# A change to a kernel

A Trainium2 kernel in raw Bass. Each change is traced through the code before it is run; then its result is given, and at the end why.

## The inputs

From the reference program:

~~~python
kernel_name = 'mk_xattn_ffn_d2_seqx_r8_3b5448'
~~~

The reference program's inputs, by name, type and shape:

~~~text
x: float32 [4, 256, 512]
ctx_4096: float32 [4, 1601, 512]
L0_xattn_Wq_d: float32 [512, 64]
L0_xattn_W_qk: float32 [64, 512]
L0_xattn_Wkv_d: float32 [512, 32]
L0_xattn_Wv_u: float32 [32, 512]
L0_ffn_weight_q: int32 [512, 512]
L0_ffn_scale: float32 [512, 4]
L0_ffn_zero_point: float32 [512, 4]
L0_ffn_bias: float32 [512]
L1_xattn_Wq: float32 [1536, 512]
L1_xattn_Wk: float32 [384, 512]
L1_xattn_Wv: float32 [384, 512]
L1_xattn_Wo: float32 [512, 1536]
L1_ffn_W: float32 [512, 512]
L1_ffn_b: float32 [512]
L1_ffn_A: float32 [512, 32]
L1_ffn_Bmat: float32 [32, 512]
L1_ffn_LiMEs: float32 [8, 32]
~~~

## The kernel

This version passes the check below. Parts that the changes do not touch are left out, as marked.

~~~python
from contextlib import ExitStack
import concourse.bass as bass
from concourse import mybir
F32 = mybir.dt.float32
F32R = mybir.dt.float32r
I32 = mybir.dt.int32
ALU = mybir.AluOpType
ACT = mybir.ActivationFunctionType
AX = mybir.AxisListType.X
ds = bass.ds
P = 128
BANK = 512
B, T, D = 4, 256, 512
NC = 1601
DC = D // P
TT = T // P
# ... lines 17 to 19 left out
H1, KV1, HD1 = 16, 4, 96
# ... lines 21 to 23 left out
GC = G * T
QT = GC // P
R, NE = 32, 8
ONE = 1
# ... lines 28 to 32 left out
class Chain:
    def __init__(self, engine, sem, per, b=0):
        self.engine, self.sem, self.n = engine, sem, 0
        self.base = b * per + ONE if per else 0
    def mark(self, ins):
        self.n += 1
        ins.then_inc(self.sem, 1)
# ... lines 40 to 46 stand in the diff
    chain.mark(dve.tensor_scalar(v[:, 0:1], mv[:, 0, 1:2], EPS, None, ALU.add))
    chain.link(dve.bn_aggr(mv[:, 1, :], st[:, 1, :]))
    chain.link(dve.tensor_scalar(v[:, 1:2], mv[:, 1, 1:2], EPS, None, ALU.add))
# ... lines 50 to 55 stand in the diff
    last = None
    for i in range(TT):
        last = dve.tensor_scalar(out[:, i, :], x[:, i, :], mv[:, i, 0:1], y[:, i:i + 1], ALU.subtract, ALU.mult)
        if i < TT - 1:
            chain.link(last)
    return last
LN_STEPS = 6 + 2 + 9 + TT - 1
def build(nc, A, out):
    q_scr = nc.dram_tensor("q_scr", (B, NG, 2, HD1, GC), F32, kind="Internal").ap()
    x_scr = nc.dram_tensor("x_scr", (B, P, TT * D), F32, kind="Internal").ap()
    lt_scr = nc.dram_tensor("lt_scr", (B, P, DC * T), F32, kind="Internal").ap()
    y_scr = nc.dram_tensor("y_scr", (B, P, TT * D), F32, kind="Internal").ap()
    z_scr = nc.dram_tensor("z_scr", (B, R, T), F32, kind="Internal").ap()
    with ExitStack() as ctx:
        ident = ctx.enter_context(nc.sbuf_tensor("ident", [P, P], F32))
        ps = ctx.enter_context(nc.psum_tensor("ps", [P, 8 * BANK], F32))
        ln = {n: ctx.enter_context(nc.sbuf_tensor(f"ln_{n}", s, F32)) for n, s in
              (("st", [P, TT, 6]), ("mv", [P, TT, 2]), ("v", [P, TT]), ("t", [P, TT]), ("u", [P, TT]), ("y", [P, TT]))}
        wo_scr = nc.dram_tensor("wo_turned", (H1 // G, HD1, G * D), F32, kind="Internal").ap()
        latent_attention_and_ffn(nc, A, ident, ps, ln, q_scr, x_scr, lt_scr)
        wkvh = ctx.enter_context(nc.sbuf_tensor("wkvh", [P, DC, 2 * KV1 * HD1], F32R))
        wkvl = ctx.enter_context(nc.sbuf_tensor("wkvl", [P, DC, 2 * KV1 * HD1], F32R))
        w1T = ctx.enter_context(nc.sbuf_tensor("w1T", [P, DC, D], F32))
        h8all = ctx.enter_context(nc.sbuf_tensor("h8all", [P, B, NE], F32))
        dlall = ctx.enter_context(nc.sbuf_tensor("dlall", [P, B, NE], F32))
        turn_weights(nc, A, ident, ps, wkvh, wkvl, wo_scr, w1T)
        grouped_attention(nc, A, ident, ps, ln, q_scr, x_scr, lt_scr, y_scr, z_scr,
                          wkvh, wkvl, wo_scr, w1T, h8all, dlall)
        mixture(nc, A, ident, ps, y_scr, z_scr, h8all, dlall, out)
def latent_attention_and_ffn(nc, A, ident, ps, ln, q_scr, x_scr, lt_scr):
    NP = 4
    rows = [BANK, BANK, BANK, NC - 3 * BANK]
    KT = -(-NC // P)
# ... lines 89 to 95 left out
    with ExitStack() as ctx:
        def sb(name, shape, dt=F32):
            return ctx.enter_context(nc.sbuf_tensor(name, shape, dt))
        def sem(name):
            return ctx.enter_context(nc.semaphore(name))
        in_loop = []
        def counted(name):
            in_loop.append(sem(name))
            return in_loop[-1]
        wqn = sb("wqn", [P, H1 * HD1 // P, D])
        w0i = sb("w0i", [P, DC, D], I32)
        w0n = sb("w0n", [P, DC, D])
        w0s = sb("w0s", [P, DC, D // P])
        w0z = sb("w0z", [P, DC, D // P])
        bias0 = sb("bias0", [P, D])
# ... lines 111 to 114 left out
        w0T = sb("w0T", [P, DC, D])
        wqT = sb("wqT", [P, DC, H1 * HD1])
        xa = sb("xa", [P, TT, D])
        xah = sb("xah", [P, TT, D])
        xaT = sb("xaT", [P, DC, T])
        x = sb("x", [P, TT, D])
        xh = sb("xh", [P, TT, D])
# ... lines 122 to 139 left out
        xa_in, x_in = counted("xa_in"), counted("x_in")
# ... lines 141 to 145 left out
        xh_done, xT_tp, xT_a, xT_d = counted("xh_ready"), counted("x_turned"), counted("xT_by_act"), counted("xT_by_dve")
# ... lines 147 to 158 left out
        def bank(i, n=BANK):
            return ps[:, i * BANK:i * BANK + n]
# ... lines 161 to 169 left out
        def _(sp):
            sp.dma_start(w0i[:, :, :], A["L0_ffn_weight_q"].rearrange("(a p) i -> p a i", p=P)).then_inc(w_0, 16)
            sp.dma_start(w0s[:, :, :], A["L0_ffn_scale"].rearrange("(a p) i -> p a i", p=P)).then_inc(w_0, 16)
            sp.dma_start(w0z[:, :, :], A["L0_ffn_zero_point"].rearrange("(a p) i -> p a i", p=P)).then_inc(w_0, 16)
            sp.dma_start(wqn[:, :, :], A["L1_xattn_Wq"].rearrange("(a p) i -> p a i", p=P)).then_inc(w_q, 16)
# ... lines 175 to 177 left out
            sp.dma_start(wqd[:, :, :], A["L0_xattn_Wq_d"].rearrange("(c p) n -> p c n", p=P)).then_inc(w_small, 16)
            for r in range(3):
                sp.dma_start(wqk[:, :, r * HD0:(r + 1) * HD0],
                             A["L0_xattn_W_qk"].rearrange("l (h e) -> l h e", e=HD0)).then_inc(w_small, 16)
                sp.dma_start(wkv[:, :, r * HD0:(r + 1) * HD0],
                             A["L0_xattn_Wkv_d"].rearrange("(c p) n -> p c n", p=P)).then_inc(w_small, 16)
# ... lines 184 to 188 left out
            with sp.Fori(0, B) as b:
                for p in range(NP):
                    sp.wait_ge(ctx_tp, ONE + b * 16 + 4 * max(p - 1, 0))
                    r0 = p * BANK
                    if rows[p] == BANK:
                        src = A["ctx_4096"][ds(b, 1), r0:r0 + BANK, :].rearrange("o (a p) d -> p (o a) d", p=P)
                        sp.dma_start(cnat[:, p % 2, :, :], src).then_inc(ctx_in[p % 2], 16)
                    else:
                        src = A["ctx_4096"][ds(b, 1), r0:r0 + rows[p], :].rearrange("o p d -> p (o d)")
                        sp.dma_start(cnat[0:rows[p], p % 2, 0, :], src).then_inc(ctx_in[p % 2], 16)
                    if p in (0, 3):
                        sp.wait_ge(*((xah_done, ONE + b) if p == 0 else (x1_st, ONE + b * 32)))
                        sp.dma_start((xa if p == 0 else x)[:, :, :],
                                     A["x"][ds(b, 1), :, :].rearrange("o (t p) d -> p (o t) d", p=P))\
                            .then_inc(xa_in if p == 0 else x_in, 16)
# ... lines 204 to 207 left out
        def _(pool):
# ... lines 209 to 222 left out
        def _(pe):
            pe.wait_ge(const, 9)
            pe.wait_ge(w_deq, 1)
            for n in range(4 + 12):
# ... lines 227 to 230 left out
                for c in range(DC):
                    src = w0n[:, n, c * P:(c + 1) * P] if n < 4 else wqn[:, n - 4, c * P:(c + 1) * P]
                    tp = pe.transpose(ps[:, (n % 2) * BANK + c * P:(n % 2) * BANK + (c + 1) * P], src, ident[:, :])
                tp.then_inc(w_tp, 1)
            pe.wait_ge(w_ev, 16)
            pe.wait_ge(w_small, 16 * 12)
            def turn_ctx(e, p):
# ... lines 238 to 242 left out
                for c in range(DC):
                    for t in range(-(-rows[p] // P)):
                        m = min(P, rows[p] - t * P)
                        tp = pe.transpose(ps[:, c * BANK + t * P:c * BANK + t * P + m],
                                          cnat[0:m, p % 2, t, c * P:(c + 1) * P], ident[0:m, 0:m])
                    tp.then_inc(ctx_tp, 1)
# ... lines 249 to 258 left out
            def turn_c(e, p):
# ... lines 260 to 265 left out
                for t in range(-(-rows[p] // P)):
                    m = min(P, rows[p] - t * P)
                    tp = pe.matmul(bank(M2)[0:m, t * HD0:(t + 1) * HD0], cf[:, t * P:t * P + m],
                                   ident[0:HD0, 0:HD0], start=True, stop=True)
                tp.then_inc(cnat_tp, 1)
            def turn_rows(src, turned):
                for half in range(2):
                    for c in range(2):
                        for t in range(TT):
                            tp = pe.transpose(bank(M0 + half)[:, c * T + t * P:c * T + (t + 1) * P],
                                              src[:, t, (2 * half + c) * P:(2 * half + c + 1) * P], ident[:, :])
                    tp.then_inc(turned, 1)
# ... lines 278 to 281 left out
            def turn_x(e, k, more):
                pe.wait_ge(xh_done, ONE + e * 2 + k + 1)
# ... lines 284 to 459 left out
        def _(act):
            for n in range(0, 16, 2):
# ... lines 462 to 465 left out
                act.copy(dst, bank(0).rearrange("p (c m) -> p c m", c=DC)).then_inc(w_ev, 1)
            def turned_ctx(e, p):
                for c in (0, 2):
                    act.wait_ge(ctx_tp, ONE + e * 16 + 4 * p + c + 1)
                    act.wait_ge(c_mm, ONE + e * 4 + p)
                    act.copy(cT[:, c, 0:rows[p]], bank(c, rows[p])).then_inc(ctxT_a, 1)
            def copy_c(e, p):
# ... lines 473 to 475 left out
                act.copy(cf[:, 0:rows[p]], bank(OB)[0:HD0, 0:rows[p]]).then_inc(cf_done, 1)
            def turned_xa(e):
                act.wait_ge(xaT_tp, ONE + e * 2 + 1)
                act.wait_ge(cq_mm, ONE + e)
                act.copy(xaT[:, 0:2, :], bank(M0).rearrange("p (c m) -> p c m", c=2)).then_inc(xaT_a, 1)
            def turned_x(e, k):
# ... lines 482 to 486 left out
                act.copy(xT[:, 0:2, :], bank(M0).rearrange("p (c m) -> p c m", c=2)).then_inc(xT_a, 1)
            def copy_queries(e, hp):
                act.wait_ge(a_mm, ONE + e * 8 + hp + 1)
                act.copy(ast[0:HD1, hp * BANK:(hp + 1) * BANK], bank(M0 + hp % 2)[0:HD1, :]).then_inc(ahi, 1)
            def rows_of(e, g):
                for half in range(2):
                    act.wait_ge(row_mm, ONE + e * 8 + 2 * g + half + 1)
                    act.mul(ast[HD1:HD1 + 1, g * GC + half * BANK:g * GC + (half + 1) * BANK],
                            bank(M0 + half)[HD1:HD1 + 1, :], -1.0).then_inc(row_done, 1)
# ... lines 496 to 502 left out
            def attend(e):
                for g in range(NG):
# ... lines 505 to 515 left out
                    act.copy(osb[:, :], bank(OB)).then_inc(o_done, 1)
            def between(e, f):
# ... lines 518 to 523 left out
                if f is not None:
# ... lines 525 to 528 left out
                    act.copy(cq[:, :], bank(M2)[0:LQ, 0:T]).then_inc(cq_done, 1)
# ... lines 530 to 539 left out
                if e is not None:
                    for hp in range(8):
                        act.wait_ge(q_mm, ONE + e * 8 + hp + 1)
                        act.wait_ge(q_st[hp % 2], ONE + e * 128 + 32 * (hp // 2))
                        act.copy(qst[:, hp % 2, 0, :], bank(M0 + hp % 2)[0:HD1, :]).then_inc(qhi, 1)
# ... lines 545 to 564 left out
        def _(dve):
# ... lines 566 to 578 left out
            def turned_ctx(e, p):
                for c in (1, 3):
                    dve.wait_ge(ctx_tp, ONE + e * 16 + 4 * p + c + 1)
                    dve.wait_ge(c_mm, ONE + e * 4 + p)
                    dve.tensor_copy(cT[:, c, 0:rows[p]], bank(c, rows[p])).then_inc(ctxT_d, 1)
            def split_c(e, p):
                lo = cst[HD0:2 * HD0, p * BANK:p * BANK + rows[p]]
                dve.wait_ge(cf_done, ONE + e * 4 + p + 1)
                dve.tensor_tensor(lo, bank(OB)[HD0:2 * HD0, 0:rows[p]], lo, ALU.subtract).then_inc(cst_done, 1)
# ... lines 588 to 598 left out
            def normalise(chain, e, k):
                dve.wait_ge(xT_tp, ONE + e * 4 + 2 * k)
                layernorm(dve, chain, xh, x, ln["st"], ln["mv"], ln["v"], ln["t"], ln["u"], ln["y"])\
                    .then_inc(xh_done, 1)
# ... lines 603 to 613 left out
            def split_queries(e, hp):
                lo = ast[2 * HD0:3 * HD0, hp * BANK:(hp + 1) * BANK]
                dve.wait_ge(ahi, ONE + e * 8 + hp + 1)
                dve.tensor_tensor(lo, bank(M0 + hp % 2)[2 * HD0:3 * HD0, :], lo, ALU.subtract).then_inc(alo, 1)
# ... lines 618 to 628 left out
            def attended(chain, e, g):
                dve.wait_ge(bd_mm, ONE + e * NG + g + 1)
                if g == 0:
                    dve.wait_ge(x_in, ONE + e * 16 + 16)
# ... lines 633 to 663 left out
            def between(chain, e, f):
# ... lines 665 to 702 left out
                for hp in range(8):
# ... lines 704 to 706 left out
                    if e is not None:
                        dve.wait_ge(qhi, ONE + e * 8 + hp + 1)
                        dve.tensor_tensor(qst[:, hp % 2, 1, :], bank(M0 + hp % 2)[0:HD1, :], qst[:, hp % 2, 0, :],
                                          ALU.subtract).then_inc(qlo, 1)
# ... lines 711 to 722 left out
def turn_weights(nc, A, ident, ps, wkvh, wkvl, wo_scr, w1T):
    with ExitStack() as ctx:
        def sem(name):
            return ctx.enter_context(nc.semaphore(name))
        W = KV1 * HD1
        wk = ctx.enter_context(nc.sbuf_tensor("wk_rows", [P, 2, W // P, D], F32))
        wo = ctx.enter_context(nc.sbuf_tensor("wo_rows", [P, DC, H1 * HD1], F32))
        w1 = ctx.enter_context(nc.sbuf_tensor("w1_rows", [P, DC, D], F32))
        woT = ctx.enter_context(nc.sbuf_tensor("woT_all", [HD1, H1, D], F32))
        kv_in, w1_in, wo_in = sem("kv_rows_in"), sem("w1_rows_in"), sem("wo_rows_in")
        tp, hi, done, wo_st = sem("rows_turned"), sem("rows_hi"), sem("rows_copied"), sem("wo_stored")
        NKV = 2 * W // P
        block = ctx.enter_context(nc.Block())
        def bank(i):
            return ps[:, i * BANK:(i + 1) * BANK]
        N = NKV + DC + H1
        @block.sync
        def _(sp):
            for i, name in enumerate(("L1_xattn_Wk", "L1_xattn_Wv")):
                sp.dma_start(wk[:, i, :, :], A[name].rearrange("(a p) i -> p a i", p=P)).then_inc(kv_in, 16)
            sp.dma_start(w1[:, :, :], A["L1_ffn_W"].rearrange("(a p) i -> p a i", p=P)).then_inc(w1_in, 16)
            sp.dma_start(wo[:, :, :], A["L1_xattn_Wo"].rearrange("(a p) i -> p a i", p=P)).then_inc(wo_in, 16)
# ... lines 745 to 750 left out
        def _(pe):
            for n in range(N):
# ... lines 753 to 757 left out
                for c in range(DC):
                    if n < NKV:
                        src = wk[:, n // 3, n % 3, c * P:(c + 1) * P]
                    elif n < NKV + DC:
                        src = w1[:, n - NKV, c * P:(c + 1) * P]
                    else:
                        h = n - NKV - DC
                        src = wo[:, c, h * HD1:(h + 1) * HD1]
                    m = pe.transpose(bank(n % 2)[0:src.shape[1], c * P:(c + 1) * P], src, ident[:, :])
                m.then_inc(tp, 1)
        @block.scalar
        def _(act):
            for n in range(N):
                act.wait_ge(tp, n + 1)
                src = bank(n % 2).rearrange("p (c m) -> p c m", c=DC)
                if n < NKV:
                    act.copy(wkvh[:, :, n * P:(n + 1) * P], src).then_inc(hi, 1)
                elif n % 2:
                    act.wait_ge(done, n)
                    dst = w1T[:, :, (n - NKV) * P:(n - NKV + 1) * P] if n < NKV + DC else woT[:, n - NKV - DC, :]
                    if n >= NKV + DC:
                        src = bank(n % 2)[0:HD1, :]
                    act.copy(dst, src).then_inc(done, 1)
        @block.vector
        def _(dve):
            for n in range(N):
                src = bank(n % 2).rearrange("p (c m) -> p c m", c=DC)
                if n < NKV:
                    dve.wait_ge(hi, n + 1)
                    dve.tensor_tensor(wkvl[:, :, n * P:(n + 1) * P], src, wkvh[:, :, n * P:(n + 1) * P], ALU.subtract)\
                        .then_inc(done, 1)
                elif n % 2 == 0:
                    dve.wait_ge(tp, n + 1)
                    dve.wait_ge(done, n)
                    dst = w1T[:, :, (n - NKV) * P:(n - NKV + 1) * P] if n < NKV + DC else woT[:, n - NKV - DC, :]
                    if n >= NKV + DC:
                        src = bank(n % 2)[0:HD1, :]
                    dve.tensor_copy(dst, src).then_inc(done, 1)
def grouped_attention(nc, A, ident, ps, ln, q_scr, x_scr, lt_scr, y_scr, z_scr, wkvh, wkvl, wo_scr, w1T, h8all,
# ... lines 797 to 802 stand in the diff
    keys = [P] * (KT - 1) + [NK - (KT - 1) * P]
    cuts = widths(NK, 4)
    NI = QT * len(cuts)
    RING = (KV1 - 1) * NI + KV1 * (1 + TT * G)
    XW = rows[-1] + 1
    with ExitStack() as ctx:
        def sb(name, shape, dt=F32):
            return ctx.enter_context(nc.sbuf_tensor(name, shape, dt))
        def sem(name):
            return ctx.enter_context(nc.semaphore(name))
        in_loop = []
        def counted(name):
            in_loop.append(sem(name))
            return in_loop[-1]
        kh = sb("kh", [HD1 + 1, KV1, NK + 1], F32R)
        kl = sb("kl", [HD1, KV1, NK + 1], F32R)
        vh = sb("vh", [P, KT, KV1, HD1 + 1], F32R)
        vl = sb("vl", [P, KT, KV1, HD1 + 1], F32R)
# ... lines 821 to 827 stand in the diff
        o = sb("o1", [P, GC])
        rec = sb("rec1", [P, G * TT])
        pm = sb("pm1", [P, QT, NP])
        mx = sb("mx1", [P, QT])
        aw = sb("aw", [P, DC, R])
        liT = sb("liT", [R, NE])
        bias8 = sb("bias8", [P, NE])
        zb = sb("zb", [R, T])
# ... lines 836 to 842 stand in the diff
        mx_mm, mx_done = counted("first_max_scores1"), counted("first_max_part1")
        ring_mm, ring_done, mxr_done = counted("ring_product"), counted("ring_read"), counted("max_ready1")
        row_mm, row_done = counted("max_turned1"), counted("max_row1")
        s_mm, phi, exp_done = counted("scores1"), counted("probs_hi"), counted("probs1")
        plo_d, plo_p = counted("probs_lo_by_dve"), counted("probs_lo_by_pool")
        av_mm, o_done = counted("values1"), counted("o_copied1")
        n_done, xT_tp, xT_a, xT_d = counted("x_normal"), counted("x_turned1"), counted("xT1_by_act"), counted("xT1_by_dve")
        z_mm, z_done, h8_mm, h8_done = counted("z_product"), counted("z_copied"), counted("h8_product"), counted("h8_kept")
        dl_mm, dl_done, h_mm, h_done = counted("dl_product"), counted("dl_kept"), counted("h_product"), counted("h_added")
        y_st, z_st = counted("y_stored"), counted("z_stored")
        step = counted("dve_step1")
        block = ctx.enter_context(nc.Block())
# ... lines 855 to 861 stand in the diff
        ph, pl = parts[:, 0, :, 0:GC], parts[:, 1, :, 0:GC]
        pf = xT[:, :, :].rearrange("p (h c) m -> p h (c m)", h=2)
        def beside(kv):
            maxima = [("max", kv + 1, i) for i in range(NI)] if kv + 1 < KV1 else []
            if kv < 1:
                return maxima
            order, maxima = maxima[:6] + [("sum", kv - 1, 0)], maxima[6:]
            for i in range(TT * G):
                order += maxima[:2] + [("out", kv - 1, i)]
                maxima = maxima[2:]
            return order + maxima
        ring = {}
        for kv in range(KV1 + 1):
# ... lines 875 to 880 stand in the diff
            with nc.allow_non_contiguous_dma(reason="256 values"):
                sp.dma_start(liT[:, :], A["L1_ffn_LiMEs"].rearrange("e r -> r e")).then_inc(w_small, 16)
            sp.dma_start(bias8[:, :], A["L1_ffn_b"][0:NE].rearrange("(a n) -> a n", a=1).to_broadcast([P, NE]))\
                .then_inc(w_small, 16)
            with sp.Fori(0, B) as b:
                def load_q(kv):
                    for part, q in ((0, qh[0:HD1, kv % 2, :]), (1, ql[:, kv % 2, :])):
                        sp.dma_start(q.bitcast(F32), q_scr[ds(b, 1), kv, part, :, :].rearrange("o p n -> p (o n)"))\
                            .then_inc(q_in[kv % 2], 16)
                def load_wo(kv):
# ... lines 891 to 911 stand in the diff
                        load_q(1)
                    if p == 3:
                        load_wo(0)
                sp.wait_ge(y_st, ONE + b * 16)
                sp.dma_start(x[:, :, :].rearrange("p a b -> p (a b)"),
                             x_scr[ds(b, 1), :, :].rearrange("o p n -> p (o n)")).then_inc(x_in, 16)
# ... lines 918 to 925 left out
        def _(pool):
# ... lines 927 to 934 left out
            with pool.Fori(0, B) as b:
                for n in range(KV1 * KT):
                    m = keys[n % KT]
                    pool.wait_ge(exp_done, ONE + b * KV1 * KT * 2 + 2 * n + 2)
                    pool.tensor_tensor(pl[0:m, n % 2, BANK:GC], pf[0:m, 1, :],
                                       ph[0:m, n % 2, BANK:GC].bitcast(F32), ALU.subtract).then_inc(plo_p, 1)
        @block.tensor
        def _(pe):
# ... lines 943 to 957 stand in the diff
                n = 0
                for l, r in ((0, 0), (1, 0), (0, 1)):
                    for c in range(DC):
# ... lines 961 to 965 left out
            def keys_of(e, p, kv):
                if kv == 0:
                    pe.wait_ge(xl_done, ONE + e * NP + p + 1)
                n, i = rows[p] + rows[p] % 2, p * KV1 + kv
                if i >= 2:
                    pe.wait_ge(klo, ONE + e * NP * KV1 + i - 1)
                else:
                    pe.wait_ge(o_done, ONE + e * KV1 * 2)
                three(bank(OB + i % 2)[0:HD1, 0:n],
                      lambda l, c: (wkvh, wkvl)[l][:, c, kv * HD1:(kv + 1) * HD1],
                      lambda r, c: (xh, xl)[r][:, p % 2, c, 0:n], lambda: None).then_inc(k_mm, 1)
            def first_max(e, p, j):
                n = p * QT + j
                if j == 0:
                    pe.wait_ge(khi, ONE + e * NP * KV1 + p * KV1 + 1)
                    if p == 0:
                        pe.wait_ge(q_in[0], ONE + e * 64 + 32)
                    if p + 1 < NP:
                        pe.wait_ge(xl_done, ONE + e * NP + p + 2)
                if n >= 4:
                    pe.wait_ge(mx_done, ONE + e * NP * QT + n - 3)
                k = rows[p] + rows[p] % 2
                pe.matmul(bank(j % 4)[:, 0:k], qh[0:HD1, 0, j * P:(j + 1) * P], kh[0:HD1, 0, p * T:p * T + k],
                          start=True, stop=True).then_inc(mx_mm, 1)
            def values_of(e, p):
                items = iter(range(QT))
                def fill():
                    j = next(items, None)
                    if j is not None:
                        first_max(e, p, j)
                for t in range(-(-rows[p] // P)):
                    i, m = 2 * p + t, min(P, rows[p] - t * P)
# ... lines 998 to 1008 left out
                    three(bank(M0 + i % 2)[0:m, 0:W],
                          lambda l, c: (xh, xl)[l][:, p % 2, c, t * P:t * P + m],
                          lambda r, c: (wkvh, wkvl)[r][:, c, W:2 * W], fill).then_inc(v_mm, 1)
                for _ in range(QT):
                    fill()
            def ring_item(e, kind, kv, i):
                n = ring[kind, kv, i]
                at = bank(M0 + n % 2)
                if n >= 2:
                    pe.wait_ge(ring_done, ONE + e * RING + n - 1)
                if kind == "max":
                    if i == 0:
                        pe.wait_ge(q_in[kv % 2], ONE + e * 64 + 32 * (kv // 2 + 1))
                    if i < 2:
                        pe.wait_ge(row_done, ONE + e * 2 * KV1 + 2 * kv)
                    j, (k0, _, k) = i // len(cuts), cuts[i % len(cuts)]
                    mm = pe.matmul(at[:, 0:k], qh[0:HD1, kv % 2, j * P:(j + 1) * P],
                                   kh[0:HD1, kv, k0:k0 + k], start=True, stop=True)
                elif kind == "sum":
                    pe.wait_ge(row_done, ONE + e * 2 * KV1 + 2 * min(kv + 2, KV1))
                    pe.wait_ge(o_done, ONE + e * 2 * KV1 + 2 * kv + 2)
                    for j in range(QT):
                        mm = pe.matmul(at[:, j:j + 1], o[HD1:HD1 + 1, j * P:(j + 1) * P], one[HD1:HD1 + 1, 0:1],
                                       start=True, stop=True)
                else:
                    if i == 0:
                        pe.wait_ge(wo_in, ONE + e * 16 * KV1 + 16 * (kv + 1))
                    h, t = i // TT, i % TT
                    mm = pe.matmul(at, o[0:HD1, h * T + t * P:h * T + (t + 1) * P], woT[:, h, :],
                                   start=True, stop=True)
                mm.then_inc(ring_mm, 1)
# ... lines 1040 to 1079 left out
            def attend(e):
                pe.wait_ge(klo, ONE + (e + 1) * NP * KV1)
                pe.wait_ge(mx_done, ONE + (e + 1) * NP * QT)
                for kv in range(KV1):
                    items = iter(beside(kv))
                    def fill():
                        item = next(items, None)
                        if item:
                            ring_item(e, *item)
# ... lines 1089 to 1099 left out
            def turn_x(e, f):
# ... lines 1101 to 1103 left out
                for half in range(2):
                    for c in range(2):
                        for t in range(TT):
                            mm = pe.transpose(bank(M0 + half)[:, c * T + t * P:c * T + (t + 1) * P],
                                              xn[:, t, (2 * half + c) * P:(2 * half + c + 1) * P], ident[:, :])
                    mm.then_inc(xT_tp, 1)
            def forward(e, f, step):
# ... lines 1111 to 1120 left out
                if step == 1:
                    pe.wait_ge(h_done, ONE + e * TT + TT)
                    for c in range(DC):
                        mm = pe.matmul(bank(M0)[0:R, 0:T], aw[:, c, :], xT[:, c, :],
                                       start=(c == 0), stop=(c == DC - 1))
                    mm.then_inc(z_mm, 1)
                    for c in range(DC):
                        mm = pe.matmul(bank(M0 + 1)[:, 0:NE], xT[:, c, 1:T:2], w1T[:, c, 0:NE],
                                       start=(c == 0), stop=(c == DC - 1))
                    mm.then_inc(h8_mm, 1)
                if step == 2:
# ... lines 1132 to 1149 stand in the diff
                        values_of(f, p)
                    if p == 1 and e is not None:
                        turn_x(e, f)
                if f is not None:
# ... lines 1154 to 1157 left out
                between(b, b + 1)
            attend(B - 1)
            between(B - 1, None)
        def turned(n):
# ... lines 1162 to 1175 stand in the diff
                act.copy(kh[0:HD1, kv, c0:c0 + n], bank(OB + i % 2)[0:HD1, 0:n]).then_inc(khi, 1)
            def copy_values(e, p):
                for t in range(-(-rows[p] // P)):
                    i, m = 2 * p + t, min(P, rows[p] - t * P)
                    act.wait_ge(v_mm, ONE + e * KT + i + 1)
                    act.copy(vh[0:m, i, :, 0:HD1], bank(M0 + i % 2)[0:m, 0:W].rearrange("p (k e) -> p k e", e=HD1))\
                        .then_inc(vhi, 1)
            def rows_of(e, kv):
                for half in range(2):
                    act.wait_ge(row_mm, ONE + e * 2 * KV1 + 2 * kv + half + 1)
                    act.mul(qh[HD1:HD1 + 1, kv % 2, half * BANK:(half + 1) * BANK],
                            bank(M0 + half)[HD1:HD1 + 1, :], -1.0).then_inc(row_done, 1)
            def attend(e):
                act.wait_ge(v_mm, ONE + (e + 1) * KT)
                act.wait_ge(h_mm, ONE + e * TT)
                act.wait_ge(h8_mm, ONE + e)
                act.wait_ge(xT_tp, ONE + e * 2)
# ... lines 1193 to 1200 stand in the diff
                            cols = slice(half * BANK, (half + 1) * BANK)
                            act.wait_ge(s_mm, ONE + e * KV1 * KT * 2 + 2 * n + half + 1)
                            act.activation(ph[0:keys[kt], n % 2, cols], src, ACT.Exp, scale=S1).then_inc(phi, 1)
# ... lines 1204 to 1209 stand in the diff
                    for half in range(2):
                        act.copy(o[0:HD1 + 1, half * BANK:(half + 1) * BANK], bank(OB + half)[0:HD1 + 1, :])\
                            .then_inc(o_done, 1)
            def forward(e, step):
                if step == 1:
                    act.wait_ge(z_mm, ONE + e + 1)
                    act.wait_ge(z_st, ONE + e * 16)
                    act.copy(zb[:, :], bank(M0)[0:R, 0:T]).then_inc(z_done, 1)
                    act.wait_ge(z_done, ONE + e + 1)
                    act.dma_start(z_scr[ds(e, 1), :, :].rearrange("o p n -> p (o n)"), zb[:, :]).then_inc(z_st, 16)
                    act.wait_ge(h_done, ONE + e * TT + TT)
                    act.dma_start(y_scr[ds(e, 1), :, :].rearrange("o p n -> p (o n)"),
# ... lines 1222 to 1233 stand in the diff
                    if f is not None:
                        copy_values(f, p)
                    if p == 1 and e is not None:
                        act.wait_ge(xT_tp, ONE + e * 2 + 1)
                        act.copy(xT[:, 0:2, :], bank(M0).rearrange("p (c m) -> p c m", c=2)).then_inc(xT_a, 1)
                if f is not None:
                    rows_of(f, 0)
            between(None, 0)
            with act.Fori(0, B - 1) as b:
                attend(b)
                between(b, b + 1)
            attend(B - 1)
# ... lines 1246 to 1258 stand in the diff
                dve.wait_ge(khi, ONE + e * NP * KV1 + i + 1)
                dve.tensor_tensor(kl[:, kv, c0:c0 + n], bank(OB + i % 2)[0:HD1, 0:n], kh[0:HD1, kv, c0:c0 + n],
                                  ALU.subtract).then_inc(klo, 1)
            def values_lo(e, p, t):
                i, m = 2 * p + t, min(P, rows[p] - t * P)
                hi, lo = (a[0:m, i, :, 0:HD1] for a in (vh, vl))
                dve.wait_ge(vhi, ONE + e * KT + i + 1)
                dve.tensor_tensor(lo, bank(M0 + i % 2)[0:m, 0:W].rearrange("p (k e) -> p k e", e=HD1), hi,
                                  ALU.subtract).then_inc(v_done, 1)
            def first_max(e, p):
                for j in range(QT):
# ... lines 1270 to 1273 left out
                    dve.wait_ge(mx_mm, ONE + e * NP * QT + p * QT + j + 1)
                    dve.reduce_max(pm[:, j, p:p + 1], bank(j % 4)[:, 0:rows[p]], AX).then_inc(mx_done, 1)
                for t in range(1, -(-rows[p] // P)):
                    values_lo(e, p, t)
            def max_all(e, kv):
                if kv == 0:
                    dve.wait_ge(mx_done, ONE + (e + 1) * NP * QT)
# ... lines 1281 to 1283 left out
                dve.reduce_max(mx[:, :], pm[:, :, 0:(NP if kv == 0 else len(cuts))], AX).then_inc(mxr_done, 1)
            def ring_item(e, kind, kv, i):
                n = ring[kind, kv, i]
                at = bank(M0 + n % 2)
                if kind == "max" and i == 0:
                    dve.wait_ge(mxr_done, ONE + e * KV1 + kv)
                if kind == "sum" and kv:
                    dve.wait_ge(ring_done, ONE + e * RING + ring["out", kv - 1, TT * G - 1] + 1)
                if kind == "sum" and not kv:
                    dve.wait_ge(ring_done, ONE + e * RING)
                if kind == "out":
                    before = ring["out", kv, i - TT] if i >= TT else ring["sum", kv, 0]
                    dve.wait_ge(ring_done, ONE + e * RING + before + 1)
                    if kv == 0 and i == 0:
                        dve.wait_ge(x_in, ONE + e * 16 + 16)
                dve.wait_ge(ring_mm, ONE + e * RING + n + 1)
                if kind == "max":
                    j, ch = i // len(cuts), i % len(cuts)
                    ins = dve.reduce_max(pm[:, j, ch:ch + 1], at[:, 0:cuts[ch][1]], AX)
                elif kind == "sum":
                    ins = dve.reciprocal(rec[:, :], at[:, 0:QT])
                else:
                    h, t = i // TT, i % TT
                    ins = dve.scalar_tensor_tensor(x[:, t, :], at, rec[:, i:i + 1], x[:, t, :], ALU.mult, ALU.add)
                ins.then_inc(ring_done, 1)
            def attend(e):
                for kv in range(KV1):
                    items = iter(beside(kv))
                    def fill(n):
                        for _ in range(n):
                            item = next(items, None)
                            if item:
                                ring_item(e, *item)
                    for kt in range(KT):
# ... lines 1318 to 1322 left out
                        dve.tensor_tensor(pl[0:m, n % 2, 0:BANK], pf[0:m, 0, :],
                                          ph[0:m, n % 2, 0:BANK].bitcast(F32), ALU.subtract).then_inc(plo_d, 1)
                        if kt + 1 < KT:
                            fill(1)
                        if not late:
# ... lines 1328 to 1336 stand in the diff
                    for t in range(TT):
                        dve.wait_ge(h_mm, ONE + e * TT + t + 1)
                        dve.tensor_tensor(x[:, t, :], bank(M0 + t), x[:, t, :], ALU.add).then_inc(h_done, 1)
                if step == 1:
                    dve.wait_ge(h8_mm, ONE + e + 1)
                    dve.tensor_tensor(h8all[:, ds(e, 1), :].rearrange("p o e -> p (o e)"), bank(M0 + 1)[:, 0:NE],
                                      bias8[:, :], ALU.add).then_inc(h8_done, 1)
                if step == 2:
                    dve.wait_ge(dl_mm, ONE + e + 1)
# ... lines 1346 to 1367 stand in the diff
                        first_max(f, p)
                    if p == 1 and e is not None:
                        dve.wait_ge(xT_tp, ONE + e * 2 + 2)
# ... lines 1371 to 1379 left out
def mixture(nc, A, ident, ps, y_scr, z_scr, h8all, dlall, out):
    NA = B * NE
    with ExitStack() as ctx:
        def sb(name, shape, dt=F32):
            return ctx.enter_context(nc.sbuf_tensor(name, shape, dt))
        def sem(name):
            return ctx.enter_context(nc.semaphore(name))
        y = sb("y", [P, B, TT, D])
        z = sb("z", [R, B, T])
        zp = sb("zp", [R + 1, B, T])
        li = sb("li", [NE, R])
        bm = sb("bm", [R + 1, D])
# ... lines 1392 to 1409 left out
        def bank(i, n=BANK):
            return ps[:, i * BANK:i * BANK + n]
        @block.sync
        def _(sp):
            sp.dma_start(bm[0:R, :], A["L1_ffn_Bmat"]).then_inc(w_in, 16)
            sp.dma_start(bm[R:R + 1, :], A["L1_ffn_b"].rearrange("(a n) -> a n", a=1)).then_inc(w_in, 16)
            sp.dma_start(li[:, :], A["L1_ffn_LiMEs"]).then_inc(w_in, 16)
# ... lines 1417 to 1424 left out
        def _(pool):
# ... lines 1426 to 1428 left out
        def _(pe):
# ... lines 1430 to 1449 left out
        def _(act):
# ... lines 1451 to 1455 left out
        def _(dve):
# ... lines 1457 to 1475 left out
            dve.tensor_tensor(lg[:, :, :], lg[:, :, :], over(r4[:, :]), ALU.subtract).then_inc(a_in, 1)
# ... lines 1477 to 1525 left out
~~~

## The check

Each version is built for the chip and then run in the instruction-level simulator with its race detector on. The run must end, and the outputs must be finite and agree with the reference within bounds. A version can fail by a data race, a semaphore race, a deadlock, NaN or inf, wrong values, a read of memory that it has not written, or a refusal by the build. The simulator fills memory that was never written with NaN and refuses most reads of bytes that still belong to an earlier tile.

## Change 1, to the kernel above

~~~diff
--- before.py
+++ after.py
@@ -40,7 +40,7 @@
     def link(self, ins):
         self.mark(ins)
         self.engine.wait_ge(self.sem, self.base + self.n)
-def layernorm(dve, chain, out, x, st, mv, v, t, u, y):
+def layernorm(dve, chain, out, x, st, mv, v, t, u, y, pause=lambda: None):
     chain.link(dve.bn_stats(st[:, 0, :], x[:, 0, :]))
     chain.mark(dve.bn_stats(st[:, 1, :], x[:, 1, :]))
     chain.link(dve.bn_aggr(mv[:, 0, :], st[:, 0, :]))
@@ -50,6 +50,7 @@
     chain.link(dve.tensor_scalar(t[:, :].bitcast(I32), v[:, :].bitcast(I32), 1, None, ALU.logical_shift_right))
     chain.link(dve.tensor_scalar(y[:, :].bitcast(I32), t[:, :].bitcast(I32), -1.0, RSQRT_GUESS, ALU.mult, ALU.add))
     for _ in range(3):
+        pause()
         chain.link(dve.tensor_tensor(t[:, :], y[:, :], y[:, :], ALU.mult))
         chain.link(dve.scalar_tensor_tensor(u[:, :], t[:, :], -0.5, v[:, :], ALU.mult, ALU.mult))
         chain.link(dve.scalar_tensor_tensor(y[:, :], u[:, :], 1.5, y[:, :], ALU.add, ALU.mult))
@@ -797,6 +798,7 @@
                       dlall):
     W = KV1 * HD1
     NP = 7
+    LAT = 5
     rows = [T] * 6 + [NC - 5 * T]
     NK = T + NC
     KT = -(-NK // P)
@@ -821,7 +823,7 @@
         qh = sb("qh", [HD1 + 1, 2, GC], F32R)
         ql = sb("ql", [HD1, 2, GC], F32R)
         woT = sb("woT", [HD1, G, D])
-        nat = sb("nat", [P, 3, D])
+        nat = sb("nat", [P, 2, 3, D])
         parts = sb("parts", [P, 2, 2, DC * XW], F32R)
         xT = sb("xT1", [P, DC, T])
         x = sb("x1", [P, TT, D])
@@ -836,7 +838,7 @@
         one = sb("one", [HD1 + 1, 2])
         w_small, const = sem("w_small1"), sem("const1")
         wo_in = counted("wo_in")
-        x_in, piece_in = counted("x1_in"), counted("piece_in")
+        x_in, piece_in = counted("x1_in"), [counted("piece_in0"), counted("piece_in1")]
         q_in = [counted("q_in0"), counted("q_in1")]
         tp, xh_done, xl_done = counted("piece_turned"), counted("piece_hi"), counted("piece_lo")
         k_mm, khi, klo, v_mm, vhi, v_done = counted("k_product"), counted("k_hi"), counted("k_lo"), counted("v_product"), counted("v_hi"), counted("v_lo")
@@ -855,7 +857,7 @@
         OB, M0 = 4, 6
         def bank(i, n=BANK):
             return ps[:, i * BANK:i * BANK + n]
-        lt = nat[:, :, :].rearrange("p a d -> p (a d)")[:, 0:DC * T].rearrange("p (c m) -> p c m", c=DC)
+        lt = nat[:, LAT % 2, :, :].rearrange("p a d -> p (a d)")[:, 0:DC * T].rearrange("p (c m) -> p c m", c=DC)
         xn = o[:, :].rearrange("p (t d) -> p t d", t=TT)
         xh = parts[:, 0, :, :].rearrange("p i (c m) -> p i c m", c=DC)
         xl = parts[:, 1, :, :].rearrange("p i (c m) -> p i c m", c=DC)
@@ -875,6 +877,8 @@
             for item in beside(kv):
                 ring[item] = len(ring)
         assert len(ring) == RING
+        def piece_loaded(e, p):
+            return ONE + e * 16 * (NP // 2, NP // 2 + 2)[p % 2 == 0] + 16 * (p // 2 + 1) + 16 * (p == NP - 1)
         @block.sync
         def _(sp):
             sp.dma_start(aw[:, :, :], A["L1_ffn_A"].rearrange("(c p) r -> p c r", p=P)).then_inc(w_small, 16)
@@ -891,21 +895,24 @@
                     used = ring["out", kv - 1, TT * G - 1] + 1 if kv else 0
                     sp.wait_ge(ring_mm, ONE + b * RING + used)
                     sp.dma_start(woT[:, :, :].rearrange("p h d -> p (h d)"), wo_scr[kv]).then_inc(wo_in, 16)
-                sp.wait_ge(tp, ONE + b * 4 * (NP - 1))
-                sp.dma_start(lt, lt_scr[ds(b, 1), :, :].rearrange("o p (c m) -> p (o c) m", c=DC))\
-                    .then_inc(piece_in, 16)
-                for p in range(1, NP):
-                    if p == 1:
-                        sp.wait_ge(xl_done, ONE + b * NP + 1)
+                for p in range(NP):
+                    if p == LAT + 2:
+                        sp.wait_ge(xl_done, ONE + b * NP + LAT + 1)
                     else:
-                        sp.wait_ge(tp, ONE + b * 4 * (NP - 1) + 4 * (p - 1))
-                    r0 = (p - 1) * T
+                        sp.wait_ge(tp, ONE + b * 4 * (NP - 1) + 4 * max(p - 1, 0))
+                    if p == LAT % 2:
+                        sp.wait_ge(xl_done, ONE + b * NP)
                     n2 = 2 * P
-                    src = A["ctx_4096"][ds(b, 1), r0:r0 + n2, :].rearrange("o (a p) d -> p (o a) d", p=P)
-                    sp.dma_start(nat[:, 0:2, :], src).then_inc(piece_in, 16)
-                    if rows[p] > n2:
-                        src = A["ctx_4096"][ds(b, 1), r0 + n2:r0 + rows[p], :].rearrange("o p d -> p (o d)")
-                        sp.dma_start(nat[0:rows[p] - n2, 2, :], src).then_inc(piece_in, 16)
+                    if p == LAT:
+                        sp.dma_start(lt, lt_scr[ds(b, 1), :, :].rearrange("o p (c m) -> p (o c) m", c=DC))\
+                            .then_inc(piece_in[p % 2], 16)
+                    else:
+                        r0 = (p if p < LAT else p - 1) * T
+                        src = A["ctx_4096"][ds(b, 1), r0:r0 + n2, :].rearrange("o (a p) d -> p (o a) d", p=P)
+                        sp.dma_start(nat[:, p % 2, 0:2, :], src).then_inc(piece_in[p % 2], 16)
+                        if rows[p] > n2:
+                            src = A["ctx_4096"][ds(b, 1), r0 + n2:r0 + rows[p], :].rearrange("o p d -> p (o d)")
+                            sp.dma_start(nat[0:rows[p] - n2, p % 2, 2, :], src).then_inc(piece_in[p % 2], 16)
                     if p == 1:
                         sp.wait_ge(s_mm, ONE + b * KV1 * KT * 2)
                         load_q(0)
@@ -943,15 +950,17 @@
             pe.wait_ge(w_small, 48)
             pe.wait_ge(const, 5)
             def turn(e, p):
-                pe.wait_ge(piece_in, ONE + e * 16 * (NP + 1) + 16 * (p + 1) + (16 if rows[p] > T else 0))
-                if p == 1:
+                pe.wait_ge(piece_in[p % 2], piece_loaded(e, p))
+                if p == 0:
                     pe.wait_ge(exp_done, ONE + e * KV1 * KT * 2)
+                elif p == 1:
+                    pe.wait_ge(xl_done, ONE + e * NP + 1)
                 else:
                     pe.wait_ge(mx_done, ONE + e * NP * QT + (p - 1) * QT)
                 for c in range(DC):
                     for t in range(-(-rows[p] // P)):
                         m = min(P, rows[p] - t * P)
-                        mm = pe.transpose(bank(c)[:, t * P:t * P + m], nat[0:m, t, c * P:(c + 1) * P],
+                        mm = pe.transpose(bank(c)[:, t * P:t * P + m], nat[0:m, p % 2, t, c * P:(c + 1) * P],
                                           ident[0:m, 0:m])
                     mm.then_inc(tp, 1)
             def three(out, lhs, rhs, fill):
@@ -1132,18 +1141,24 @@
                     pe.wait_ge(z_done, ONE + e + 1)
                     pe.matmul(bank(M0)[:, 0:NE], zb[:, 1:T:2], liT[:, :], start=True, stop=True).then_inc(dl_mm, 1)
             def between(e, f):
+                outs = iter(beside(KV1) if e is not None else [])
+                def out(n):
+                    for _ in range(n):
+                        item = next(outs, None)
+                        if item:
+                            ring_item(e, *item)
                 for p in range(NP):
-                    if f is not None and p + 1 < NP:
-                        turn(f, p + 1)
-                    if p == 0 and e is not None:
-                        outs = iter(beside(KV1))
-                        ring_item(e, *next(outs))
+                    if p == 0:
+                        if f is not None:
+                            turn(f, 0)
+                        out(4)
                     for kv in range(KV1):
                         if f is not None:
+                            if kv == (2 if p == 0 else 0) and p + 1 < NP and p + 1 != LAT:
+                                turn(f, p + 1)
                             keys_of(f, p, kv)
-                        if p == 0 and e is not None:
-                            ring_item(e, *next(outs))
-                            ring_item(e, *next(outs))
+                        if p == 0:
+                            out(1 if kv < KV1 - 1 else 2)
                         if kv == 1 and e is not None and 2 <= p < 5:
                             forward(e, f, p - 2)
                     if f is not None:
@@ -1162,14 +1177,13 @@
             return ps[:, 0:DC * BANK].rearrange("p (c m) -> p c m", c=DC)[:, :, 0:n]
         @block.scalar
         def _(act):
-            def latents_hi(e):
-                act.wait_ge(piece_in, ONE + e * 16 * (NP + 1) + 16)
-                act.wait_ge(v_mm, ONE + e * KT)
-                act.copy(xh[:, 0, :, 0:rows[0]], lt).then_inc(xh_done, 1)
             def piece_hi(e, p):
-                act.wait_ge(tp, ONE + e * 4 * (NP - 1) + 4 * p)
                 act.wait_ge(v_mm, ONE + e * KT + 2 * max(p - 1, 0))
-                act.copy(xh[:, p % 2, :, 0:rows[p]], turned(rows[p])).then_inc(xh_done, 1)
+                if p == LAT:
+                    act.wait_ge(piece_in[p % 2], piece_loaded(e, p))
+                else:
+                    act.wait_ge(tp, ONE + e * 4 * (NP - 1) + 4 * (p + 1 if p < LAT else p))
+                act.copy(xh[:, p % 2, :, 0:rows[p]], lt if p == LAT else turned(rows[p])).then_inc(xh_done, 1)
             def keys_hi(e, p, kv):
                 i, n, c0 = p * KV1 + kv, rows[p] + rows[p] % 2, p * T
                 act.wait_ge(k_mm, ONE + e * NP * KV1 + i + 1)
@@ -1193,8 +1207,6 @@
                 for kv in range(KV1):
                     for kt in range(KT):
                         n = kv * KT + kt
-                        if kt == KT - 1 and kv + 1 < KV1:
-                            rows_of(e, kv + 1)
                         act.wait_ge(av_mm, ONE + e * KV1 * KT + max(n - 1, 0))
                         for half in range(2):
                             src = bank((n % 2) * 2 + half)[0:keys[kt], :]
@@ -1204,6 +1216,8 @@
                             act.wait_ge((plo_d, plo_p)[half], ONE + e * KV1 * KT + n)
                             act.activation(pf[0:keys[kt], half, :], src, ACT.Exp, scale=S1)\
                                 .then_inc(exp_done, 1)
+                    if kv + 1 < KV1:
+                        rows_of(e, kv + 1)
                     act.wait_ge(av_mm, ONE + e * KV1 * KT + (kv + 1) * KT)
                     if kv:
                         act.wait_ge(ring_mm, ONE + e * RING + ring["out", kv - 1, TT * G - 1] + 1)
@@ -1222,12 +1236,12 @@
                                   x[:, :, :].rearrange("p a b -> p (a b)")).then_inc(y_st, 16)
             def between(e, f):
                 if f is not None:
-                    latents_hi(f)
+                    piece_hi(f, 0)
                 for p in range(NP):
-                    if f is not None and p + 1 < NP:
-                        piece_hi(f, p + 1)
                     for kv in range(KV1):
                         if f is not None:
+                            if kv == (2 if p == 0 else 0) and p + 1 < NP:
+                                piece_hi(f, p + 1)
                             keys_hi(f, p, kv)
                         if kv == 1 and e is not None and 2 <= p < 5:
                             forward(e, p - 2)
@@ -1246,13 +1260,10 @@
             between(B - 1, None)
         @block.vector
         def _(dve):
-            def latents_lo(e):
-                dve.wait_ge(xh_done, ONE + e * NP + 1)
-                dve.tensor_tensor(xl[:, 0, :, 0:rows[0]], lt, xh[:, 0, :, 0:rows[0]].bitcast(F32), ALU.subtract)\
-                    .then_inc(xl_done, 1)
             def piece_lo(e, p):
                 dve.wait_ge(xh_done, ONE + e * NP + p + 1)
-                dve.tensor_tensor(xl[:, p % 2, :, 0:rows[p]], turned(rows[p]), xh[:, p % 2, :, 0:rows[p]],
+                whole, hi = (lt if p == LAT else turned(rows[p])), xh[:, p % 2, :, 0:rows[p]]
+                dve.tensor_tensor(xl[:, p % 2, :, 0:rows[p]], whole, hi.bitcast(F32) if p == LAT else hi,
                                   ALU.subtract).then_inc(xl_done, 1)
             def keys_lo(e, p, kv):
                 i, n, c0 = p * KV1 + kv, rows[p] + rows[p] % 2, p * T
@@ -1328,9 +1339,9 @@
                             fill(2)
                         if kv + 1 < KV1 and kt == KT - 3:
                             max_all(e, kv + 1)
-            def normalise(chain, e):
+            def normalise(chain, e, pause):
                 dve.wait_ge(ring_done, ONE + (e + 1) * RING)
-                layernorm(dve, chain, xn, x, ln["st"], ln["mv"], ln["v"], ln["t"], ln["u"], ln["y"])\
+                layernorm(dve, chain, xn, x, ln["st"], ln["mv"], ln["v"], ln["t"], ln["u"], ln["y"], pause)\
                     .then_inc(n_done, 1)
             def forward(e, step):
                 if step == 0:
@@ -1346,22 +1357,31 @@
                     dve.tensor_copy(dlall[:, ds(e, 1), :].rearrange("p o e -> p (o e)"), bank(M0)[:, 0:NE])\
                         .then_inc(dl_done, 1)
             def between(chain, e, f):
-                if f is not None:
-                    latents_lo(f)
+                outs = iter(beside(KV1) if e is not None else [])
+                def out(n):
+                    for _ in range(n):
+                        item = next(outs, None)
+                        if item:
+                            ring_item(e, *item)
+                if f is not None:
+                    piece_lo(f, 0)
+                out(4)
                 for p in range(NP):
-                    if p == 0 and e is not None:
-                        outs = iter(beside(KV1))
-                        ring_item(e, *next(outs))
+                    kvs = iter(range(KV1))
+                    def next_keys():
+                        kv = next(kvs, None)
+                        if kv is not None and f is not None:
+                            if kv == 2 and p == 0:
+                                piece_lo(f, 1)
+                            keys_lo(f, p, kv)
+                            if kv == 0 and 0 < p < NP - 1:
+                                piece_lo(f, p + 1)
                     for kv in range(KV1):
-                        if f is not None:
-                            keys_lo(f, p, kv)
-                            if kv == 0 and p + 1 < NP:
-                                piece_lo(f, p + 1)
-                        if p == 0 and e is not None:
-                            ring_item(e, *next(outs))
-                            ring_item(e, *next(outs))
+                        next_keys()
+                        if p == 0:
+                            out(1 if kv < KV1 - 1 else 2)
                         if kv == 0 and p == 1 and e is not None:
-                            normalise(chain, e)
+                            normalise(chain, e, next_keys)
                         if kv == 1 and e is not None and 2 <= p < 5:
                             forward(e, p - 2)
                     if f is not None:
~~~

### Trace

1. The hunks in order.
 - `layernorm` gains `pause`, called at the head of each of its three Newton rounds.
 - `LAT = 5` is new: the latents move from piece 0 to piece 5.
 - `nat` becomes `[P, 2, 3, D]`.
 - `piece_in` becomes two semaphores.
 - `lt` now lies in `nat` slot 1.
 - `piece_loaded` gives the wait values, and the SP load loop is rewritten.
 - PE `turn` has new waits. PE `between` changes the places of turns and ring items.
 - ACT `latents_hi` is folded into `piece_hi`, and `rows_of` moves behind the kt loop.
 - ACT `between`, DVE `piece_lo`, `normalise` and DVE `between` follow suit.

2. Does SBUF still hold it? G = 4, GC = 1024, QT = 8, NK = 1857, KT = 15. Bytes per partition:
 - ident 512, ln 96, wkvh and wkvl 24576, w1T 8192, h8all and dlall 256: 33632.
 - kh and kl 2 x 29728 = 59456, running 93088.
 - vh and vl 2 x 23280 = 46560, running 139648.
 - qh and ql 16384, woT 8192, nat 12288, parts 20608: running 197120.
 - xT, x and o 12288: 209408.
 - rec 32, pm 224, mx 32, aw 512, liT 32, bias8 32, zb 1024, one 8: 211304.
 The Trainium skill's SBUF page gives about 208 KiB usable. The margin is about 1,500 bytes; rounding each small tensor up to 32 bytes adds under 200. It fits, though tightly. One extra semaphore is small beside the 256 on the core, of which some are reserved.

3. Do the pieces cover the keys once? Pieces 0..4 use `r0 = p * T`, 0..1024. Piece 5 is the latents. Piece 6 uses (6-1)*256 = 1280 with 321 rows, ending at 1601. `kh` columns and `vh` tiles both follow p*256 and 2p+t, so keys and values are permuted alike, which softmax and its sum ignore. Piece 6 keeps slot 0 and its padded column 321, as before.

4. Do the `piece_in` counts match? Even pieces 0, 2, 4, 6 make 5 DMAs and odd ones 3 per batch; `(NP // 2, NP // 2 + 2)` is (3, 5). Piece 6: 16*4 + 16 = 80 = 5*16. Piece 5: 48 = 3*16. Exact.

5. Can a later DMA fill an earlier wait, or overwrite `nat`?
 - p=2 waits tp 4 (piece 0 turned), p=3 waits 8, p=4 waits 12, p=5 waits 16 (piece 3 turned, slot 1 free), p=6 waits 20 (piece 4 turned).
 - `p == LAT + 2` is 7 and never taken.
 - At the next batch p=0 waits 24b, so piece 6 is turned.
 - Slot 1 last held `lt`, which PE does not read; p=1 waits `xl_done, ONE + b * NP`. DVE's xl for piece 5 follows `xh_done`, which follows ACT's wait on `piece_in[1]` and its read.
 Each same-parity DMA is issued only after the preceding wait on that semaphore has passed, as the DMA page's rule on shared semaphores asks.

6. PSUM banks 0..3.
 - turn(0) waits all earlier `exp_done`, the last score readers.
 - turn(1), issued before first_max(0), waits `xl_done` e*7+1, so both readers of piece 0's transposes are through.
 - first_max(0,0) then waits xl_done +2, piece 1 read out.
 - turn(2) waits mx_done 8.
 - Middle: at p=4 no turn is issued; first_max(4) waits xl_done +6, the latents, which DVE makes after keys_lo(4,0).
 - Last: turn(6) at p=5 waits mx_done 40, all of pieces 0..4; first_max(5) waits +7.
 No overlap remains.

7. `tp` on ACT: piece 0 waits 4, piece 4 waits 20, piece 6 waits 24, with six turned pieces at 4 each. Slot reuse of `xh`: piece_hi(p) waits v_mm 2(p-1), hence values of pieces 0..p-2. Piece 6 waits 10, pieces 0..4. Correct.

8. `parts` also holds `ph` and `pl`. Could piece_hi(f,0) overwrite probabilities still read? Its tp wait comes from turn(f,0), which PE issues behind all value products of the batch; matmuls complete in order by the TensorE page. Those products need both `plo_d` and `plo_p`, so Pool and DVE reads are over. `piece_lo` follows through `xh_done`. Closed.

9. Ring items in `between`: `beside(4)` has one sum and eight outs, nine. `out(4)`, then 1+1+1+2, gives nine on PE and DVE alike, all in p=0 as before. For e None the list is empty.
 PE order: turn0, 4 items, k0, 1, k1, 1, turn1, k2, 1, k3, 2. DVE: lo0, 4 items, k0, 1, k1, 1, lo1, k2, 1, k3, 2. ACT: hi0, k0, k1, hi1, k2, k3. Could lo0 block the first items? It needs hi0, which needs turn0, which PE issues first. Besides its load, turn1 needs lo0 only, already behind. No cycle.

10. DVE p=1: `next_keys` gives keys_lo(1,0) and piece_lo(2); normalise then pauses three times for kv 1, 2, 3; later calls return None. Could that hang? Those need khi, and so keys_of(1,1..3), which PE issues before `turn_x`, the consumer of `n_done`. turn(2) needs first_max(0), issued on DVE at the end of p=0. Inside the chain, `y` was linked before each pause, `keys_lo` touches no ln buffer, and its increments go to klo, so the chain count is unchanged. For other p the loop issues every kv, and piece_lo(p+1) for p = 1..5 gives 2..6, with 0 and 1 made in p=0.

11. `rows_of` after the loop: can PE need row_done(kv+1) before ACT gets there? ACT's last exps need s_mm of n, av count n-1, and plo of n-1, all work of the current kv. In the printed items, those of beside(kv) need row_done only up to row kv, written at the end of kv-1. The next kv's first items wait `row_done` 2(kv+1) of their own index (max) or `min(kv + 2, KV1)` (sum), so M0 banks stay guarded while ACT reads later. `rows_of` still precedes the av_mm wait and the o copy, so a look-ahead score product waiting on the row is released. The PE loop body of `attend` is left out; with at most one score ahead, which two bank pairs permit, s(n) is issued before the row wait. No cycle is shown.

12. SP progress: piece loads never depend on forward; `y_st` is waited for after all seven. load_q(0) waits prior scores, load_wo(0) at p=3 waits prior ring products, all issued in p=0. For the next batch, pieces 0 and 1 load during attention into `nat`, which aliases nothing else. Free of cycles.

13. Operand legality: the latent subtraction keeps the `bitcast(F32)` form with both SBUF inputs at partition 0. `lt` is 1024 of the slot's 1536 values, shape [P,4,256], same as `xh[:, 1, :, 0:256]`. The transposes read only `nat[0:65, 0, 2]` for the short tile, which its DMA writes.

14. No fault stands. The riskiest access is the latent DMA into `nat` slot 1 and its overwrite by the next batch's piece 1; `sp.wait_ge(xl_done, ONE + b * NP)` closes it. Remaining doubt is the slim SBUF margin and the unseen PE attend body around the moved `rows_of`. The forecast is a pass.

Verdict before the run: it passes the check (chance of passing: 86 in 100).

### Result

The version passed the check.

## Why change 1 passed

A near version failed with a semaphore race:

~~~text
SemaphoreRace: PE (I-5802) waits for semaphore $164 piece_in >= 17, which can be met by SP (I-5351) (incremented it to 17) and also by SP (I-5362) (incremented it to 33): on hardware the wait may pass after either.
~~~

From that version to this one:

~~~diff
--- before.py
+++ after.py
@@ -839,5 +839,5 @@
         w_small, const = sem("w_small1"), sem("const1")
         wo_in = counted("wo_in")
-        x_in, piece_in = counted("x1_in"), counted("piece_in")
+        x_in, piece_in = counted("x1_in"), [counted("piece_in0"), counted("piece_in1")]
         q_in = [counted("q_in0"), counted("q_in1")]
         tp, xh_done, xl_done = counted("piece_turned"), counted("piece_hi"), counted("piece_lo")
@@ -878,4 +878,6 @@
                 ring[item] = len(ring)
         assert len(ring) == RING
+        def piece_loaded(e, p):
+            return ONE + e * 16 * (NP // 2, NP // 2 + 2)[p % 2 == 0] + 16 * (p // 2 + 1) + 16 * (p == NP - 1)
         @block.sync
         def _(sp):
@@ -904,12 +906,12 @@
                     if p == LAT:
                         sp.dma_start(lt, lt_scr[ds(b, 1), :, :].rearrange("o p (c m) -> p (o c) m", c=DC))\
-                            .then_inc(piece_in, 16)
+                            .then_inc(piece_in[p % 2], 16)
                     else:
                         r0 = (p if p < LAT else p - 1) * T
                         src = A["ctx_4096"][ds(b, 1), r0:r0 + n2, :].rearrange("o (a p) d -> p (o a) d", p=P)
-                        sp.dma_start(nat[:, p % 2, 0:2, :], src).then_inc(piece_in, 16)
+                        sp.dma_start(nat[:, p % 2, 0:2, :], src).then_inc(piece_in[p % 2], 16)
                         if rows[p] > n2:
                             src = A["ctx_4096"][ds(b, 1), r0 + n2:r0 + rows[p], :].rearrange("o p d -> p (o d)")
-                            sp.dma_start(nat[0:rows[p] - n2, p % 2, 2, :], src).then_inc(piece_in, 16)
+                            sp.dma_start(nat[0:rows[p] - n2, p % 2, 2, :], src).then_inc(piece_in[p % 2], 16)
                     if p == 1:
                         sp.wait_ge(s_mm, ONE + b * KV1 * KT * 2)
@@ -949,5 +951,5 @@
             pe.wait_ge(const, 5)
             def turn(e, p):
-                pe.wait_ge(piece_in, ONE + e * 16 * (NP + 1) + 16 * (p + 1) + (16 if rows[p] > T else 0))
+                pe.wait_ge(piece_in[p % 2], piece_loaded(e, p))
                 if p == 0:
                     pe.wait_ge(exp_done, ONE + e * KV1 * KT * 2)
@@ -1179,5 +1181,5 @@
                 act.wait_ge(v_mm, ONE + e * KT + 2 * max(p - 1, 0))
                 if p == LAT:
-                    act.wait_ge(piece_in, ONE + e * 16 * (NP + 1) + 16 * (p + 1))
+                    act.wait_ge(piece_in[p % 2], piece_loaded(e, p))
                 else:
                     act.wait_ge(tp, ONE + e * 4 * (NP - 1) + 4 * (p + 1 if p < LAT else p))
~~~

The place most easily broken is loading ahead into the two halves of `nat`. In the first batch piece 1's gates, `sp.wait_ge(tp, ...)` at 1 and `sp.wait_ge(xl_done, ONE + b * NP)` at 1, are met at the start, so the loads of pieces 0 and 1 are in flight together. The near version counted both on one `piece_in`. PE's wait for 17 could be met by either load; the message names the increments to 17 and 33. The DMA page of the Trainium skill gives the rule: one semaphore per in-flight slot, since a later DMA's early engine completions can fill the count.

`piece_in[p % 2]` with `piece_loaded` provides that. Even pieces add 16*5 = 80 per batch, odd ones 16*3 = 48. Piece 2 is issued only after `tp` shows piece 0 turned, hence after PE's wait on that semaphore passed; pieces 3 to 6 follow the same pattern. Piece 6's two loads share one count, but the only wait there needs both. Across batches, piece 0 waits for `tp` at 24 per batch, and piece 1 for `xl_done`, which follows ACT's wait for the latents.

The kernel before the change had one `piece_in` and one `nat`; its `xl_done` and `tp` gates held each load until the previous piece was consumed. The simulator pass proves nothing about the chip.

The trace in hindsight. The forecast was right. Steps 4 and 5 decided it: 80 and 48 per batch, and each same-parity load held behind the preceding wait.

Step 11 is false in "wait `row_done` 2(kv+1) of their own index": the code has `2 * kv` for a max item's own kv, so the max items of the loop turn after kv wait for 2(kv+2). Rows 0 to kv+1 supply that, so its conclusion stands. Step 12's "all issued in p=0" is false for the scores and for most ring products, which `attend` issues. Its "piece loads never depend on forward" is true only of direct waits: piece 6 waits for piece 4's turn, which PE issues at p=3, behind `forward(e, f, 0)` at p=2. The pieces that PE turns before that `forward` are 0 to 3, whose loads do not wait for it, so this makes no cycle.

Steps 8, 10 and 11 leaned on left-out PE lines: the waits of the value products, the wait of `turn_x` and the order in `attend`. The result settles the doubt about SBUF space and shows no deadlock from the moved `rows_of` in the simulator.

To carry over. When a staging buffer becomes two slots and loads run ahead, check that no two loads in flight share a semaphore on which a wait needs only the first, and recount the per-slot totals across the loop's batches.
